# A change to a kernel

A Trainium2 kernel in Tile for eight cores. Each change is traced through the code before it is run; then its result is given, and at the end why.

## The inputs

From the reference program:

~~~python
kernel_name = 'mk_seq_preln_d1_jaxref_r4_23bb2a'
~~~

The reference program's inputs, by name, type and shape, before any split over the cores:

~~~text
L0_attn_x: bfloat16 [8, 512, 256]
L0_attn_Wq: bfloat16 [256, 256]
L0_attn_bq: bfloat16 [256]
L0_attn_Wk: bfloat16 [256, 256]
L0_attn_bk: bfloat16 [256]
L0_attn_Wv: bfloat16 [256, 256]
L0_attn_bv: bfloat16 [256]
L0_attn_Wo: bfloat16 [256, 256]
L0_attn_bo: bfloat16 [256]
L0_ffn_router_w: bfloat16 [256, 8]
L0_ffn_router_b: bfloat16 [8]
L0_ffn_w_c_fc: bfloat16 [8, 256, 1024]
L0_ffn_b_c_fc: bfloat16 [8, 1, 1024]
L0_ffn_w_gate: bfloat16 [8, 256, 1024]
L0_ffn_b_gate: bfloat16 [8, 1, 1024]
L0_ffn_w_c_proj: bfloat16 [8, 1024, 256]
L0_ffn_b_c_proj: bfloat16 [8, 1, 256]
~~~

## The kernel

This version passes the check below. Lines that stand in the diff are not repeated here, as marked.

~~~python
import numpy as np
import ml_dtypes
import concourse.bass as bass
import concourse.tile as tile
from concourse import mybir
from concourse.kernels.custom_comms.mesh import tile_mesh_allgather_device
BF = mybir.dt.bfloat16
F32 = mybir.dt.float32
U32 = mybir.dt.uint32
ACTF = mybir.ActivationFunctionType
ALU = mybir.AluOpType
NE = 8
CAP = 153
SL = 160
EPS = 1e-5
SHIFT = (34.0, 62.0, 70.0)
def input_shard_spec():
    return {"L0_attn_x": (("core_a", "core_b", "hbm"), None, None)}
def _tables():
    p = np.arange(128)
    ident = np.eye(128)
    perm = np.zeros((128, 128))
    perm[p, p ^ 1] = 1.0
    upper = (p[:, None] <= p[None, :]).astype(np.float64)
    ones = np.ones((128, 128))
    iota1 = np.tile(np.arange(1, SL + 1)[None, :], (128, 1))
    small = np.concatenate([ident, perm, upper, ones, iota1], axis=1)
    inv = 1.0 / (10000.0 ** (np.arange(0, 16, 2, dtype=np.float32) / 16.0))
    ang = np.arange(512, dtype=np.float32)[None, :] * inv[((p % 16) // 2)][:, None].astype(np.float32)
    sign = np.where(p % 2 == 0, -1.0, 1.0)[:, None]
# ... lines 31 to 37 stand in the diff
    PS = bass.MemoryType.PSUM
    x = ins["L0_attn_x"]
    out = outs[0]
    small_np, rope_np, f32_np = _tables()
    small_d = nc.inline_tensor(small_np, name="tab_small")
    rope_d = nc.inline_tensor(rope_np, name="tab_rope")
# ... lines 44 to 93 stand in the diff
        lg = kp.tile([128, 4, 8], F32, name="lg")
        mx8 = kp.tile([128, 4, 8], F32, name="mx8")
# ... lines 96 to 281 stand in the diff
                nc.vector.max_index(out=ix8[:, tb, :], in_max=mx8[:, tb, :], in_values=lg[:, tb, :])
                nc.vector.tensor_copy(out=ixf[:, tb, :], in_=ix8[:, tb, 0:2])
                for k in range(2):
                    nc.vector.tensor_scalar(out=oh[:, k, tb, :], in0=iota8, scalar1=ixf[:, tb, k:k + 1], scalar2=None,
# ... lines 286 to 302 stand in the diff
                tc.tile_pool(name="work", bufs=2, reuse_waits="tile") as work:
            pos = ps_a.tile([128, 8, 8], F32, tag="a", name="pos")
            ohf = oh[:].rearrange("p k t e -> p (k t) e")
            for b in range(7):
                nc.tensor.matmul(pos[:, b + 1:8, :], lhsT=ones, rhs=ohf[:, b:b + 1, :].to_broadcast([128, 7 - b, 8]),
                                 start=(b == 0), stop=False, skip_group_check=True)
            nc.tensor.matmul(pos[:].rearrange("p b e -> p (b e)"), lhsT=upper, rhs=ohf.rearrange("p b e -> p (b e)"),
                             start=False, stop=True, skip_group_check=True)
            sel = mp.tile([128, 2, 4, 8], F32, name="sel")
            q = mp.tile([128, 4, 8], F32, name="q")
            nc.vector.tensor_tensor(out=sel[:].rearrange("p k t e -> p (k t) e"), in0=pos[:], in1=ohf, op=ALU.mult)
            nc.vector.tensor_add(out=q[:], in0=sel[:, 0], in1=sel[:, 1])
            D = mp.tile([128, 4, 8, SL], BF, name="D")
            G = mp.tile([128, 4, 8, SL], BF, name="G")
            for e in range(NE):
                for tb in range(4):
                    nc.vector.tensor_scalar(out=D[:, tb, e, 0:CAP], in0=iota1[:, 0:CAP], scalar1=q[:, tb, e:e + 1],
                                            scalar2=None, op0=ALU.is_equal)
            qc = mp.tile([128, 4, 8], F32, name="qc")
            nc.gpsimd.tensor_scalar(out=qc[:], in0=q[:], scalar1=float(CAP), scalar2=None, op0=ALU.min)
            dd = mp.tile([128, 4], F32, name="dd")
            nc.gpsimd.tensor_sub(out=dd[:], in0=mx8[:, :, 1], in1=mx8[:, :, 0])
            e2 = mp.tile([128, 4], F32, name="e2")
            nc.scalar.activation(out=e2[:], in_=dd[:], func=ACTF.Exp)
            p1 = mp.tile([128, 4], F32, name="p1")
            nc.vector.tensor_scalar(out=p1[:], in0=e2[:], scalar1=1.0, scalar2=None, op0=ALU.add)
            nc.vector.reciprocal(out=p1[:], in_=p1[:])
            p2 = mp.tile([128, 4], F32, name="p2")
            nc.gpsimd.tensor_mul(out=p2[:], in0=e2[:], in1=p1[:])
            pa = mp.tile([128, 4, 8], F32, name="pa")
            pb = mp.tile([128, 4, 8], F32, name="pb")
            pe = mp.tile([128, 4, 8], F32, name="pe")
            nc.gpsimd.tensor_mul(out=pa[:], in0=oh[:, 0], in1=p1[:].unsqueeze(2).to_broadcast([128, 4, 8]))
            nc.gpsimd.tensor_mul(out=pb[:], in0=oh[:, 1], in1=p2[:].unsqueeze(2).to_broadcast([128, 4, 8]))
            nc.gpsimd.tensor_add(out=pe[:], in0=pa[:], in1=pb[:])
            peb = mp.tile([128, 4, 8], BF, name="peb")
            nc.gpsimd.tensor_copy(out=peb[:], in_=pe[:])
            for e in range(NE):
                for tb in range(4):
                    nc.gpsimd.tensor_scalar(out=G[:, tb, e, :], in0=iota1, scalar1=qc[:, tb, e:e + 1],
                                            scalar2=pe[:, tb, e:e + 1], op0=ALU.is_equal, op1=ALU.mult)
            act = [mp.tile([128, 8, SL], BF, name=f"act{e}") for e in range(NE)]
            for e in range(NE):
                nc.gpsimd.memset(act[e][:, :, CAP:SL], 0.0)
# ... lines 347 to 353 stand in the diff
                for cc in range(2):
                    ps = ps_a.tile([128, 2, CAP], F32, tag="a", name="ps_d")
                    for tb in range(4):
                        nc.tensor.matmul(ps[:], lhsT=xn2[:, tb, cc * 128:(cc + 1) * 128], rhs=D[:, tb, 2 * pr:2 * pr + 2, 0:CAP],
                                         start=(tb == 0), stop=(tb == 3))
                    nc.vector.tensor_copy(out=t[:, cc], in_=ps[:])
                return t
            def ffn(e, ein):
                u = work.tile([128, 8, CAP], F32, name="u")
                for hc in range(8):
                    hg = ps_hg.tile([128, 2, CAP], F32, name="hg")
                    for i, w in ((1, wg[e]), (0, wfc[e])):
                        for cc in range(2):
                            nc.tensor.matmul(hg[:, i, :], lhsT=w[:, cc, hc * 128:(hc + 1) * 128], rhs=ein[:, cc, e % 2, :],
                                             start=(cc == 0), stop=(cc == 1))
                    gs = work.tile([128, CAP], F32, name="gs", bufs=3)
                    nc.scalar.activation(out=gs[:], in_=hg[:, 1, :], func=ACTF.Identity,
                                         bias=bfg[:, 64 + e * 8 + hc:65 + e * 8 + hc], scale=1.0)
                    nc.vector.scalar_tensor_tensor(out=u[:, hc, :], in0=hg[:, 0, :], scalar=bfg[:, e * 8 + hc:e * 8 + hc + 1],
                                                   in1=gs[:], op0=ALU.add, op1=ALU.mult)
                    if hc % 4 == 3:
                        nc.scalar.activation(out=act[e][:, hc - 3:hc + 1, 0:CAP], in_=u[:, hc - 3:hc + 1, :], func=ACTF.Silu)
            def gtrans(e):
                pst = ps_a.tile([128, 512], BF, tag="a", name="ps_g")
                for tb in range(4):
                    nc.tensor.transpose(pst[:, tb * 128:(tb + 1) * 128], G[:, tb, e, 0:128], ident)
                nc.scalar.copy(out=GT[:, e, :], in_=pst[:])
            def gtrans_left(grp):
                pst = ps_a.tile([128, 512], BF, tag="a", name="ps_g")
                for tb in range(4):
                    t = work.tile([128, 4, 32], BF, name="gl")
                    nc.gpsimd.tensor_copy(out=t[:], in_=G[:, tb, 4 * grp:4 * grp + 4, 128:160])
                    nc.tensor.transpose(pst[:, tb * 128:(tb + 1) * 128], t[:].rearrange("p a b -> p (a b)"), ident)
                nc.scalar.copy(out=GTl[:, grp, :], in_=pst[:])
            def comb_start(half):
                cb = ps_c.tile([128, 4, 128], F32, tag=f"c{half}", name=f"comb{half}")
                comb[half] = cb
                for tb in range(4):
                    nc.tensor.matmul(cb[:, tb, :], lhsT=peT[:, tb * 128:(tb + 1) * 128], rhs=bproj[:, half * 128:(half + 1) * 128],
                                     start=(tb == 0), stop=False, skip_group_check=True)
            def combine(half, lhs, eo, last=False):
                for tb in range(4):
                    nc.tensor.matmul(comb[half][:, tb, :], lhsT=lhs[:, tb * 128:(tb + 1) * 128], rhs=eo[:],
                                     start=False, stop=last, skip_group_check=True)
            def proj(e, half):
                ps = ps_p.tile([128, 128], F32, tag="p", name="ps_p")
                for hc in range(8):
                    nc.tensor.matmul(ps[:], lhsT=act[e][:, hc, 0:128], rhs=wpj[e][:, hc, half * 128:(half + 1) * 128],
                                     start=(hc == 0), stop=(hc == 7))
                eo = work.tile([128, 128], BF, name="eo", bufs=3)
                nc.vector.tensor_copy(out=eo[:], in_=ps[:])
                combine(half, GT[:, e, :], eo)
            def proj_left(grp, half, last):
                ps = ps_p.tile([128, 128], F32, tag="p", name="ps_pl")
                for hc in range(8):
                    for j in range(4):
                        e = 4 * grp + j
                        nc.tensor.matmul(ps[32 * j:32 * j + 32, :], lhsT=act[e][:, hc, 128:160],
                                         rhs=wpj[e][:, hc, half * 128:(half + 1) * 128], start=(hc == 0), stop=(hc == 7),
                                         skip_group_check=True)
                eo = work.tile([128, 128], BF, name="eo", bufs=3)
# ... lines 415 to 422 stand in the diff
                if e % 2 == 1 and e < 7:
                    nxt = dispatch((e + 1) // 2)
                ffn(e, ein)
                if e == 0:
                    pst = ps_a.tile([8, 512], BF, tag="a", name="ps_pe")
                    for tb in range(4):
                        nc.tensor.transpose(pst[:, tb * 128:(tb + 1) * 128], peb[:, tb, :], ident)
                    nc.vector.tensor_copy(out=peT[:], in_=pst[:])
                    comb_start(0)
                    comb_start(1)
                gtrans(e)
                if e > 0:
                    proj(e - 1, 0)
                if e in (4, 7):
                    gtrans_left(0 if e == 4 else 1)
                if e == 4:
                    proj_left(0, 0, False)
                if nxt is not None:
                    ein = nxt
# ... lines 442 to 455 stand in the diff
~~~

## The check

Each version is built for the chip and then run in the instruction-level simulator with its race detector on. The run must end, and the outputs must be finite and agree with the reference within bounds. A version can fail by a data race, a semaphore race, a deadlock, NaN or inf, wrong values, a read of memory that it has not written, or a refusal by the build. The simulator fills memory that was never written with NaN and refuses most reads of bytes that still belong to an earlier tile. Tile gives a tile its slot at its first write; tiles of one tag take their slots in the order in which the code first writes them, while other ready work may be reordered; a deadlock over slots is found when the kernel is built.

## Change 1, to the kernel above

~~~diff
--- before.py
+++ after.py
@@ -31,7 +31,8 @@
     rope = np.concatenate([np.cos(ang), np.sin(ang) * sign], axis=1)
     f32 = np.concatenate(
         [np.tile(np.arange(8)[None, :], (128, 1)),
-         ((p // 16) % 2 == 0)[:, None], ((p // 16) % 2 == 1)[:, None], np.full((128, 1), -0.5), ident], axis=1)
+         ((p // 16) % 2 == 0)[:, None], ((p // 16) % 2 == 1)[:, None], np.full((128, 1), -0.5), ident,
+         -(p == 2)[:, None].astype(np.float64), np.zeros((128, 2))], axis=1)
     return (small.astype(ml_dtypes.bfloat16), rope.astype(np.float32), f32.astype(np.float32))
 def kernel(tc, ins, outs):
     nc = tc.nc
@@ -44,50 +45,39 @@
     f32_d = nc.inline_tensor(f32_np, name="tab_f32")
     with tc.tile_pool(name="wts", bufs=1) as wp, tc.tile_pool(name="keep", bufs=1) as kp:
         x_sb = kp.tile([128, 4, 256], BF, name="x_sb")
-        for tb in range(4):
-            nc.sync.dma_start(out=x_sb[:, tb, :], in_=x[0, tb * 128:(tb + 1) * 128, :])
         small = kp.tile([128, 4 * 128 + SL], BF, name="small")
+        wnat = kp.tile([128, 4, 2, 256], BF, name="wnat")
+        rope = kp.tile([128, 2, 512], F32, name="rope")
+        f32t = kp.tile([128, 142], F32, name="f32t")
+        rowsB = kp.tile([8, 128], BF, name="rowsB")
+        bo_row = kp.tile([1, 256], BF, name="bo_row")
+        rw = kp.tile([128, 2, 8], BF, name="rw")
+        rb_b = kp.tile([128, 8], BF, name="rb_b")
+        rowsA = kp.tile([128, 128], BF, name="rowsA")
+        bproj = kp.tile([8, 256], BF, name="bproj")
+        def wload(eng, i):
+            eng.dma_start(out=wnat[:, i, :, :], in_=ins["L0_attn_" + ["Wq", "Wk", "Wv", "Wo"][i]].rearrange("(a p) c -> p a c", p=128))
+        for i in range(2):
+            nc.sync.dma_start(out=x_sb[:, 2 * i:2 * i + 2, :], in_=x[0, 256 * i:256 * i + 256, :].rearrange("(a p) c -> p a c", p=128))
         nc.scalar.dma_start(out=small[:], in_=small_d[:, :])
+        wload(nc.scalar, 1)
+        wload(nc.sync, 0)
+        nc.gpsimd.dma_start(out=f32t[:], in_=f32_d[:, :])
+        for i, n in enumerate(["bq", "bk", "bv", "bo"]):
+            nc.gpsimd.dma_start(out=rowsB[2 * i:2 * i + 2, :], in_=ins["L0_attn_" + n].rearrange("(a p) -> a p", p=128))
+        nc.sync.dma_start(out=rope[:].rearrange("p a b -> p (a b)"), in_=rope_d[:, :])
+        wload(nc.scalar, 2)
+        wload(nc.sync, 3)
+        nc.gpsimd.dma_start(out=bo_row[:], in_=ins["L0_attn_bo"][:].unsqueeze(0))
+        nc.gpsimd.dma_start(out=rw[:], in_=ins["L0_ffn_router_w"].rearrange("(a p) e -> p a e", p=128))
+        nc.gpsimd.dma_start(out=rb_b[:], in_=ins["L0_ffn_router_b"][:].partition_broadcast(128))
         ident, perm = small[:, 0:128], small[:, 128:256]
         ident_perm = small[:, 0:256]
         upper, ones = small[:, 256:384], small[:, 384:512]
         iota1 = small[:, 512:512 + SL]
-        wnat = kp.tile([128, 4, 2, 256], BF, name="wnat")
-        for i, n in enumerate(["Wq", "Wk", "Wv", "Wo"]):
-            eng = nc.scalar if i % 2 == 0 else nc.sync
-            eng.dma_start(out=wnat[:, i, :, :], in_=ins["L0_attn_" + n].rearrange("(a p) c -> p a c", p=128))
-        rope = kp.tile([128, 2, 512], F32, name="rope")
-        nc.sync.dma_start(out=rope[:].rearrange("p a b -> p (a b)"), in_=rope_d[:, :])
-        f32t = kp.tile([128, 139], F32, name="f32t")
-        nc.gpsimd.dma_start(out=f32t[:], in_=f32_d[:, :])
         iota8 = f32t[:, 0:8]
         identf = f32t[:, 11:139]
-        rowsB = kp.tile([6, 128], BF, name="rowsB")
-        for i, n in enumerate(["bq", "bk", "bo"]):
-            nc.gpsimd.dma_start(out=rowsB[2 * i:2 * i + 2, :], in_=ins["L0_attn_" + n].rearrange("(a p) -> a p", p=128))
-        bv_b = kp.tile([128, 256], BF, name="bv_b")
-        nc.gpsimd.dma_start(out=bv_b[:], in_=ins["L0_attn_bv"][:].partition_broadcast(128))
-        bo_b = kp.tile([128, 256], BF, name="bo_b")
-        nc.gpsimd.dma_start(out=bo_b[:], in_=ins["L0_attn_bo"][:].partition_broadcast(128))
-        rw = kp.tile([128, 2, 8], BF, name="rw")
-        nc.gpsimd.dma_start(out=rw[:], in_=ins["L0_ffn_router_w"].rearrange("(a p) e -> p a e", p=128))
-        rb_b = kp.tile([128, 8], BF, name="rb_b")
-        nc.gpsimd.dma_start(out=rb_b[:], in_=ins["L0_ffn_router_b"][:].partition_broadcast(128))
-        rowsA = kp.tile([128, 128], BF, name="rowsA")
-        nc.gpsimd.dma_start(out=rowsA[0:64, :], in_=ins["L0_ffn_b_c_fc"].rearrange("e o (a p) -> (e o a) p", p=128))
-        nc.gpsimd.dma_start(out=rowsA[64:128, :], in_=ins["L0_ffn_b_gate"].rearrange("e o (a p) -> (e o a) p", p=128))
-        bproj = kp.tile([8, 256], BF, name="bproj")
-        nc.gpsimd.dma_start(out=bproj[:], in_=ins["L0_ffn_b_c_proj"].rearrange("e o c -> (e o) c"))
-        wfc, wg, wpj = [], [], []
-        for e in range(NE):
-            a = wp.tile([128, 2, 1024], BF, name=f"wfc{e}")
-            b = wp.tile([128, 2, 1024], BF, name=f"wg{e}")
-            c = wp.tile([128, 8, 256], BF, name=f"wpj{e}")
-            nc.sync.dma_start(out=a[:], in_=ins["L0_ffn_w_c_fc"][e].rearrange("(a p) h -> p a h", p=128))
-            nc.sync.dma_start(out=b[:], in_=ins["L0_ffn_w_gate"][e].rearrange("(a p) h -> p a h", p=128))
-            nc.sync.dma_start(out=c[:], in_=ins["L0_ffn_w_c_proj"][e].rearrange("(a p) c -> p a c", p=128))
-            wfc.append(a), wg.append(b), wpj.append(c)
-        xb = kp.tile([128, 4, 256], F32, name="xb")
+        onesrow = small[0:1, 384:512]
         x1 = kp.tile([128, 4, 256], F32, name="x1")
         xn2 = kp.tile([128, 4, 256], BF, name="xn2")
         oh = kp.tile([128, 2, 4, 8], BF, name="oh")
@@ -96,186 +86,260 @@
         ix8 = kp.tile([128, 4, 8], U32, name="ix8")
         ixf = kp.tile([128, 4, 2], F32, name="ixf")
         bfg = kp.tile([128, 128], F32, name="bfg")
-        rinv = kp.tile([128, 2, 2, 4, 4], F32, name="rinv")
-        with tc.tile_pool(name="attn_sb", bufs=1) as ap_, tc.tile_pool(name="awork", bufs=2) as awork, tc.tile_pool(name="ps_mm", bufs=2, space=PS) as ps_mm, \
-                tc.tile_pool(name="ps_sc", bufs=2, space=PS) as ps_sc, tc.tile_pool(name="ps_pv", bufs=2, space=PS) as ps_pv:
+        with tc.tile_pool(name="attn_sb", bufs=1) as ap_, tc.tile_pool(name="awork", bufs=2) as awork, \
+                tc.tile_pool(name="ps_sc", bufs=3, space=PS) as ps_sc, tc.tile_pool(name="ps_pv", bufs=1, space=PS) as ps_pv, \
+                tc.tile_pool(name="ps_mm", bufs=1, space=PS) as ps_mm:
+            def sc_tile(dt=F32):
+                return ps_sc.tile([128, 2, 512], dt, tag="sc", name="sc")
+            def mm_tile(dt=F32):
+                return ps_mm.tile([128, 512], dt, tag="mm", name="mm")
+            mv1 = ap_.tile([128, 4, 2], F32, name="mv1")
+            rstd1 = ap_.tile([128, 4], F32, name="rstd1")
+            for tb in range(4):
+                st = awork.tile([128, 6], F32, name="st", bufs=4)
+                nc.vector.bn_stats(out=st[:], in_=x_sb[:, tb, :])
+                nc.vector.bn_aggr(out=mv1[:, tb, :], in_=st[:])
+            ve = awork.tile([128, 4], F32, name="ve1")
+            nc.vector.tensor_scalar(out=ve[:], in0=mv1[:, :, 1], scalar1=EPS, scalar2=None, op0=ALU.add)
+            nc.gpsimd.tensor_tensor(out=rstd1[:], in0=ve[:], in1=f32t[:, 10:11].to_broadcast([128, 4]), op=ALU.pow)
+            st5 = ap_.tile([128, 4, 5], BF, name="st5")
+            nm1 = ap_.tile([128, 4], F32, name="nm1")
+            nc.vector.tensor_scalar(out=nm1[:], in0=mv1[:, :, 0], scalar1=-1.0, scalar2=None, op0=ALU.mult)
+            for j in (0, 2):
+                nc.vector.tensor_copy(out=st5[:, :, j], in_=nm1[:])
+            nc.vector.tensor_sub(out=st5[:, :, 1], in0=nm1[:], in1=st5[:, :, 0])
+            std1 = ap_.tile([128, 4], F32, name="std1")
+            nc.vector.tensor_mul(out=std1[:], in0=ve[:], in1=rstd1[:])
+            nc.vector.tensor_copy(out=st5[:, :, 3], in_=std1[:])
+            nc.vector.tensor_sub(out=st5[:, :, 4], in0=std1[:], in1=st5[:, :, 3])
+            xT = ap_.tile([128, 2, 512], BF, name="xT")
+            pst = sc_tile(BF)
+            for cc in range(2):
+                for tb in range(4):
+                    nc.tensor.transpose(pst[:, cc, tb * 128:(tb + 1) * 128], x_sb[:, tb, cc * 128:(cc + 1) * 128], ident)
+            nc.scalar.copy(out=xT[:], in_=pst[:])
             wqkT = ap_.tile([128, 2, 2, 2, 2, 128], BF, name="wqkT")
-            for w in range(2):
-                for cc in range(2):
-                    ps = ps_mm.tile([128, 512], F32, tag="mm", name="ps_w")
-                    for oc in range(2):
-                        nc.tensor.matmul(ps[:, oc * 256:(oc + 1) * 256], lhsT=wnat[:, w, oc, cc * 128:(cc + 1) * 128],
-                                         rhs=ident_perm, start=True, stop=True)
-                    nc.scalar.copy(out=wqkT[:, w, cc].rearrange("p a b c -> p (a b c)"), in_=ps[:])
-            wvT = ap_.tile([128, 2, 256], BF, name="wvT")
-            woT = ap_.tile([128, 2, 272], BF, name="woT")
-            for w, dst in ((2, wvT), (3, woT)):
-                ps = ps_mm.tile([128, 512], F32, tag="mm", name="ps_w")
+            for w in (1, 0):
+                ps = sc_tile()
                 for cc in range(2):
                     for oc in range(2):
-                        nc.tensor.matmul(ps[:, cc * 256 + oc * 128:cc * 256 + (oc + 1) * 128],
-                                         lhsT=wnat[:, w, oc, cc * 128:(cc + 1) * 128], rhs=ident, start=True, stop=True)
-                nc.vector.tensor_copy(out=dst[:, :, 0:256], in_=ps[:].rearrange("p (a b) -> p a b", a=2))
-            mv1 = ap_.tile([128, 4, 2], F32, name="mv1")
-            rstd1 = ap_.tile([128, 4], F32, name="rstd1")
-            xnT = ap_.tile([128, 2, 2, 512], BF, name="xnT")
-            xnf = ap_.tile([128, 4, 256], F32, name="xnf")
-            xnh = ap_.tile([128, 2, 4, 256], BF, name="xnh")
+                        nc.tensor.matmul(ps[:, cc, oc * 256:(oc + 1) * 256], lhsT=wnat[:, w, oc, cc * 128:(cc + 1) * 128],
+                                         rhs=ident_perm, start=True, stop=True)
+                dst = wqkT[:, w].rearrange("p c a b d -> p c (a b d)")
+                if w == 1:
+                    nc.scalar.copy(out=dst, in_=ps[:])
+                else:
+                    nc.vector.tensor_copy(out=dst, in_=ps[:])
+            psb = mm_tile()
+            nc.tensor.matmul(psb[:, 0:8], lhsT=rowsB[:], rhs=small[0:8, 0:8], start=True, stop=True)
+            bcol = ap_.tile([128, 8], BF, name="bcol")
+            nc.vector.tensor_copy(out=bcol[:], in_=psb[:, 0:8])
+            bl = ap_.tile([128, 6, 5], BF, name="bl")
+            nc.gpsimd.memset(bl[:], 0.0)
+            for j in (3, 4):
+                nc.gpsimd.tensor_copy(out=bl[:, :, j], in_=bcol[:, 0:6])
+            m5 = ap_.tile([128, 5], BF, name="m5")
+            nc.gpsimd.memset(m5[:, 0:3], 1.0)
+            nc.gpsimd.memset(m5[:, 3:5], 0.0)
+            wr = ap_.tile([5, 2, 512], BF, name="wr")
+            wrh = ap_.tile([5, 2, 512], BF, name="wrh")
+            psr = sc_tile()
+            for w in (1, 0):
+                for cc in range(2):
+                    nc.tensor.matmul(psr[0:5, w, :], lhsT=m5[:], rhs=wqkT[:, w, cc].rearrange("p a b d -> p (a b d)"),
+                                     start=(cc == 0), stop=False, skip_group_check=True)
+                for oc in range(2):
+                    nc.tensor.matmul(psr[0:5, w, oc * 256:(oc + 1) * 256], lhsT=bl[:, w * 2 + oc, :], rhs=ident_perm,
+                                     start=False, stop=(oc == 1), skip_group_check=True)
+            for w in (1, 0):
+                nc.scalar.copy(out=wrh[:, w, :], in_=psr[0:5, w, :])
+                nc.vector.scalar_tensor_tensor(out=wr[:, w, :], in0=wrh[:, w, :], scalar=f32t[0:5, 139:140], in1=psr[0:5, w, :],
+                                               op0=ALU.mult, op1=ALU.add)
+            xr = ap_.tile([5, 512], BF, name="xr")
+            psx = mm_tile(BF)
             for tb in range(4):
-                st = awork.tile([128, 6], F32, name="st")
-                nc.vector.bn_stats(out=st[:], in_=x_sb[:, tb, :])
-                nc.vector.bn_aggr(out=mv1[:, tb, :], in_=st[:])
-                ve = awork.tile([128, 1], F32, name="ve")
-                nc.vector.tensor_scalar(out=ve[:], in0=mv1[:, tb, 1:2], scalar1=EPS, scalar2=None, op0=ALU.add)
-                nc.gpsimd.tensor_tensor(out=rstd1[:, tb:tb + 1], in0=ve[:], in1=f32t[:, 10:11], op=ALU.pow)
-                nc.vector.tensor_scalar(out=xnf[:, tb, :], in0=x_sb[:, tb, :], scalar1=mv1[:, tb, 0:1],
-                                        scalar2=rstd1[:, tb:tb + 1], op0=ALU.subtract, op1=ALU.mult)
-                nc.scalar.copy(out=xnh[:, 0, tb, :], in_=xnf[:, tb, :])
-                nc.vector.tensor_sub(out=xnh[:, 1, tb, :], in0=xnf[:, tb, :], in1=xnh[:, 0, tb, :])
-            for hl in range(2):
-                for cc in range(2):
-                    pst = ps_mm.tile([128, 512], BF, tag="mm", name="ps_t")
-                    for tb in range(4):
-                        nc.tensor.transpose(pst[:, tb * 128:(tb + 1) * 128], xnh[:, hl, tb, cc * 128:(cc + 1) * 128], ident)
-                    if cc == 0:
-                        nc.scalar.copy(out=xnT[:, cc, hl, :], in_=pst[:])
-                    else:
-                        nc.vector.tensor_copy(out=xnT[:, cc, hl, :], in_=pst[:])
-            TERMS = [(0, 0), (1, 0), (0, 1), (1, 1)]
-            psb = ps_mm.tile([128, 512], F32, tag="mm", name="ps_b")
-            nc.tensor.matmul(psb[:, 0:6], lhsT=rowsB[:], rhs=small[0:6, 0:6], start=True, stop=True)
-            bcol = ap_.tile([128, 6], BF, name="bcol")
-            nc.vector.tensor_copy(out=bcol[:], in_=psb[:, 0:6])
-            bcf = ap_.tile([128, 8], F32, name="bcf")
-            nc.tensor.matmul(psb[:, 8:12], lhsT=perm, rhs=bcol[:, 0:4], start=True, stop=True)
-            nc.vector.tensor_copy(out=bcf[:, 0:4], in_=bcol[:, 0:4])
-            nc.vector.tensor_copy(out=bcf[:, 4:8], in_=psb[:, 8:12])
+                nc.tensor.transpose(psx[0:5, tb * 128:(tb + 1) * 128], st5[:, tb, :], ident)
+            nc.vector.tensor_copy(out=xr[:], in_=psx[0:5, :])
+            psc = sc_tile()
+            for tb in range(4):
+                nc.tensor.matmul(psc[:, 0, tb * 128:(tb + 1) * 128], lhsT=rstd1[:, tb:tb + 1].to_broadcast([128, 128]), rhs=identf,
+                                 start=True, stop=True)
+            roper = ap_.tile([128, 2, 512], F32, name="roper")
+            for v in range(2):
+                nc.vector.tensor_mul(out=roper[:, v, :], in0=rope[:, v, :], in1=psc[:, 0, :])
             qT = [ap_.tile([128, 512], F32, name=f"qT{c}") for c in range(2)]
             kT = [ap_.tile([128, 2, 512], F32, name=f"kT{c}") for c in range(2)]
             def qk_proj(c):
-                for w in range(2):
-                    ab = []
+                for w in (1, 0):
+                    ps = sc_tile()
                     for var in range(2):
-                        ps = ps_mm.tile([128, 512], F32, tag="mm", name="ps_qk")
-                        for n, (cc, hl) in enumerate(TERMS):
-                            nc.tensor.matmul(ps[:], lhsT=wqkT[:, w, cc, c, var, :], rhs=xnT[:, cc, hl, :],
-                                             start=(n == 0), stop=(n == 3))
-                        t = awork.tile([128, 512], F32, name=f"rope{var}")
-                        col = var * 4 + w * 2 + c
-                        nc.vector.scalar_tensor_tensor(out=t[:], in0=ps[:], scalar=bcf[:, col:col + 1],
-                                                       in1=rope[:, var, :], op0=ALU.add, op1=ALU.mult)
-                        ab.append(t)
+                        for cc in range(2):
+                            nc.tensor.matmul(ps[:, var, :], lhsT=wqkT[:, w, cc, c, var, :], rhs=xT[:, cc, :],
+                                             start=(cc == 0), stop=False)
+                        nc.tensor.matmul(ps[:, var, :], lhsT=wr[:, w, c * 256 + var * 128:c * 256 + var * 128 + 128], rhs=xr[:],
+                                         start=False, stop=True)
+                    t = awork.tile([128, 2, 512], F32, name="ropet")
+                    nc.vector.tensor_mul(out=t[:], in0=ps[:], in1=roper[:])
                     if w == 0:
-                        nc.vector.tensor_add(out=qT[c][:], in0=ab[0][:], in1=ab[1][:])
+                        nc.gpsimd.tensor_add(out=qT[c][:], in0=t[:, 0], in1=t[:, 1])
                     else:
-                        kr = awork.tile([128, 512], F32, name="kr")
-                        nc.vector.tensor_add(out=kr[:], in0=ab[0][:], in1=ab[1][:])
-                        for par in range(2):
-                            nc.vector.tensor_scalar(out=kT[c][:, par, :], in0=kr[:], scalar1=f32t[:, 8 + par:9 + par],
-                                                    scalar2=None, op0=ALU.mult)
+                        kr = awork.tile([128, 512], F32, name="kr", bufs=1)
+                        nc.vector.tensor_add(out=kr[:], in0=t[:, 0], in1=t[:, 1])
+                        nc.scalar.activation(out=kT[c][:, 0, :], in_=kr[:], func=ACTF.Copy, scale=f32t[:, 8:9])
+                        nc.vector.tensor_scalar(out=kT[c][:, 1, :], in0=kr[:], scalar1=f32t[:, 9:10],
+                                                scalar2=None, op0=ALU.mult)
             qk_proj(0)
+            wvT = ap_.tile([128, 2, 256], BF, name="wvT")
+            woT = ap_.tile([128, 2, 272], BF, name="woT")
+            ps = sc_tile()
+            for cc in range(2):
+                for oc in range(2):
+                    nc.tensor.matmul(ps[:, 0, cc * 256 + oc * 128:cc * 256 + (oc + 1) * 128],
+                                     lhsT=wnat[:, 2, oc, cc * 128:(cc + 1) * 128], rhs=ident, start=True, stop=True)
+                    nc.tensor.matmul(ps[:, 1, cc * 256 + oc * 128:cc * 256 + (oc + 1) * 128],
+                                     lhsT=wnat[:, 3, oc, cc * 128:(cc + 1) * 128].rearrange("p (g q d) -> p q g d", g=4, q=2),
+                                     rhs=ident, start=True, stop=True)
+            nc.scalar.copy(out=wvT[:], in_=ps[:, 0].rearrange("p (a b) -> p a b", a=2))
+            nc.scalar.copy(out=woT[:, :, 0:256], in_=ps[:, 1].rearrange("p (a b) -> p a b", a=2))
+            psv = mm_tile()
+            for cc in range(2):
+                nc.tensor.matmul(psv[0:5, 0:256], lhsT=m5[:], rhs=wvT[:, cc, :], start=(cc == 0), stop=False, skip_group_check=True)
+            for oc in range(2):
+                nc.tensor.matmul(psv[0:5, oc * 128:(oc + 1) * 128], lhsT=bl[:, 4 + oc, :], rhs=ident,
+                                 start=False, stop=(oc == 1), skip_group_check=True)
+            wrv = ap_.tile([5, 2, 256], BF, name="wrv")
+            nc.scalar.copy(out=wrv[:, 1, :], in_=psv[0:5, 0:256])
+            nc.vector.scalar_tensor_tensor(out=wrv[:, 0, :], in0=wrv[:, 1, :], scalar=f32t[0:5, 139:140], in1=psv[0:5, 0:256],
+                                           op0=ALU.mult, op1=ALU.add)
             va = ap_.tile([128, 4, 16, 32], F32, name="va")
             nc.gpsimd.memset(va[:, :, :, 16:17], 1.0)
             nc.gpsimd.memset(va[:, :, :, 17:32], 0.0)
+            ps = sc_tile()
             for tb in range(4):
-                ps = ps_mm.tile([128, 512], F32, tag="mm", name="ps_v")
-                for n, (cc, hl) in enumerate(TERMS):
-                    nc.tensor.matmul(ps[:, 0:256], lhsT=xnT[:, cc, hl, tb * 128:(tb + 1) * 128], rhs=wvT[:, cc, :],
-                                     start=(n == 0), stop=(n == 3))
-                nc.vector.tensor_tensor(out=va[:, tb, :, 0:16], in0=ps[:, 0:256].rearrange("p (h d) -> p h d", d=16),
-                                        in1=bv_b[:].rearrange("p (h d) -> p h d", d=16), op=ALU.add)
-            qk_proj(1)
+                pv_ = ps[:, tb // 2, (tb % 2) * 256:(tb % 2 + 1) * 256]
+                for cc in range(2):
+                    nc.tensor.matmul(pv_, lhsT=xT[:, cc, tb * 128:(tb + 1) * 128], rhs=wvT[:, cc, :], start=(cc == 0), stop=False)
+                nc.tensor.matmul(pv_, lhsT=xr[:, tb * 128:(tb + 1) * 128], rhs=wrv[:, 0, :], start=False, stop=True)
+            for tb in range(4):
+                pv_ = ps[:, tb // 2, (tb % 2) * 256:(tb % 2 + 1) * 256]
+                nc.scalar.activation(out=va[:, tb, :, 0:16], in_=pv_.rearrange("p (h d) -> p h d", d=16), func=ACTF.Copy,
+                                     scale=rstd1[:, tb:tb + 1])
             bo_rep = ap_.tile([128, 2, 128], BF, name="bo_rep")
+            nc.gpsimd.tensor_copy(out=bo_rep[:], in_=bcol[:, 6:8].unsqueeze(2).to_broadcast([128, 2, 128]))
+            psr2 = mm_tile()
             for cc in range(2):
-                nc.gpsimd.tensor_copy(out=bo_rep[:, cc, :], in_=bcol[:, 4 + cc:5 + cc].to_broadcast([128, 128]))
-            psr = ps_mm.tile([128, 512], F32, tag="mm", name="ps_r")
-            for cc in range(2):
-                nc.tensor.matmul(psr[:, 0:8], lhsT=ones, rhs=rw[:, cc, :], start=(cc == 0), stop=(cc == 1))
-            for cc in range(2):
-                nc.tensor.matmul(psr[:, 8:16], lhsT=bo_rep[:, cc, :], rhs=rw[:, cc, :], start=(cc == 0), stop=(cc == 1))
+                nc.tensor.matmul(psr2[:, 0:8], lhsT=ones, rhs=rw[:, cc, :], start=(cc == 0), stop=(cc == 1))
             for oc in range(2):
                 for cc in range(2):
-                    nc.tensor.matmul(psr[:, 16 + oc * 8:24 + oc * 8], lhsT=wnat[:, 3, cc, oc * 128:(oc + 1) * 128],
+                    nc.tensor.matmul(psr2[:, 16 + oc * 8:24 + oc * 8],
+                                     lhsT=wnat[:, 3, cc, oc * 128:(oc + 1) * 128].rearrange("p (g q d) -> p q g d", g=4, q=2),
                                      rhs=rw[:, cc, :], start=(cc == 0), stop=(cc == 1))
-            for tb in range(4):
-                for n, (cc, hl) in enumerate(TERMS):
-                    nc.tensor.matmul(psr[:, 32 + tb * 8:40 + tb * 8], lhsT=xnT[:, cc, hl, tb * 128:(tb + 1) * 128],
-                                     rhs=rw[:, cc, :], start=(n == 0), stop=(n == 3))
-            sbo = ap_.tile([128, 2, 8], F32, name="sbo")
-            nc.vector.tensor_copy(out=sbo[:].rearrange("p a b -> p (a b)"), in_=psr[:, 0:16])
-            w2v = psr[:, 16:32].rearrange("p (a b) -> p a b", a=2)
+            nsw = ap_.tile([128, 8], F32, name="nsw")
+            nc.vector.tensor_scalar(out=nsw[:], in0=psr2[:, 0:8], scalar1=-1.0, scalar2=None, op0=ALU.mult)
+            w2v = psr2[:, 16:32].rearrange("p (a b) -> p a b", a=2)
             nc.vector.tensor_copy(out=woT[:, :, 256:264], in_=w2v)
             nc.vector.tensor_sub(out=woT[:, :, 264:272], in0=w2v, in1=woT[:, :, 256:264])
-            std1 = ap_.tile([128, 4], F32, name="std1")
-            nc.vector.scalar_tensor_tensor(out=std1[:], in0=mv1[:, :, 1], scalar=EPS, in1=rstd1[:], op0=ALU.add, op1=ALU.mult)
-            r0 = ap_.tile([128, 4, 8], F32, name="r0")
-            for tb in range(4):
-                tmp = awork.tile([128, 8], F32, name="r0t")
-                nc.vector.scalar_tensor_tensor(out=tmp[:], in0=psr[:, 32 + tb * 8:40 + tb * 8], scalar=std1[:, tb:tb + 1],
-                                               in1=sbo[:, 1, :], op0=ALU.mult, op1=ALU.add)
-                nc.vector.scalar_tensor_tensor(out=r0[:, tb, :], in0=sbo[:, 0, :], scalar=mv1[:, tb, 0:1],
-                                               in1=tmp[:], op0=ALU.mult, op1=ALU.add)
-                nc.gpsimd.tensor_add(out=xb[:, tb, :], in0=x_sb[:, tb, :], in1=bo_b[:])
-            attn = ap_.tile([128, 4, 256], F32, name="attn")
-            attnT = ap_.tile([128, 2, 2, 512], BF, name="attnT")
+            qk_proj(1)
+            nc.gpsimd.dma_start(out=rowsA[0:64, :], in_=ins["L0_ffn_b_c_fc"].rearrange("e o (a p) -> (e o a) p", p=128))
+            nc.gpsimd.dma_start(out=rowsA[64:128, :], in_=ins["L0_ffn_b_gate"].rearrange("e o (a p) -> (e o a) p", p=128))
+            nc.gpsimd.dma_start(out=bproj[:], in_=ins["L0_ffn_b_c_proj"].rearrange("e o c -> (e o) c"))
+            wfc, wg, wpj = [], [], []
+            for e in range(NE):
+                a = wp.tile([128, 2, 1024], BF, name=f"wfc{e}")
+                b = wp.tile([128, 2, 1024], BF, name=f"wg{e}")
+                c = wp.tile([128, 8, 256], BF, name=f"wpj{e}")
+                nc.sync.dma_start(out=a[:], in_=ins["L0_ffn_w_c_fc"][e].rearrange("(a p) h -> p a h", p=128))
+                nc.sync.dma_start(out=b[:], in_=ins["L0_ffn_w_gate"][e].rearrange("(a p) h -> p a h", p=128))
+                nc.sync.dma_start(out=c[:], in_=ins["L0_ffn_w_c_proj"][e].rearrange("(a p) c -> p a c", p=128))
+                wfc.append(a), wg.append(b), wpj.append(c)
             mv2 = ap_.tile([128, 4, 2], F32, name="mv2")
             rstd2 = ap_.tile([128, 4], F32, name="rstd2")
-            def attention(c, par):
-                pv = ps_pv.tile([128, 512], F32, name="pv")
-                for kb in (3, 2, 1, 0):
-                    n = 512 - 128 * kb
-                    for gp in range(2):
-                        sc = ps_sc.tile([128, 2, 512], F32, name="sc")
-                        pt = awork.tile([128, 2, 512], F32, name="pt", bufs=4)
-                        for b in range(2):
-                            g = 2 * gp + b
-                            nc.tensor.matmul(sc[:, b, 0:n], lhsT=kT[c][32 * g:32 * g + 32, par, kb * 128:(kb + 1) * 128],
-                                             rhs=qT[c][32 * g:32 * g + 32, kb * 128:512], start=True, stop=True)
-                        for lo, hi, sh in (((0, 16, SHIFT[0]), (16, 128, SHIFT[1]), (128, 512, SHIFT[2])) if kb == 0
-                                           else ((0, n, SHIFT[2]),)):
-                            nc.scalar.activation(out=pt[:, :, lo:hi], in_=sc[:, :, lo:hi], func=ACTF.Exp, scale=0.25, bias=-sh)
-                        dv = pt[:, :, 0:128]
-                        nc.gpsimd.affine_select(out=dv, in_=dv, pattern=[[0, 2], [1, 128]], compare_op=ALU.is_ge,
-                                                fill=0.0, base=0, channel_multiplier=-1)
-                        for b in range(2):
-                            g = 2 * gp + b
-                            nc.tensor.matmul(pv[32 * g:32 * g + 32, kb * 128:512], lhsT=va[:, kb, c * 8 + 2 * g + par, :],
-                                             rhs=pt[:, b, 0:n], start=(kb == 3), stop=(kb == 0), skip_group_check=True)
-                u = awork.tile([128, 512], F32, name="ut")
-                nc.scalar.copy(out=u[:], in_=pv[:])
-                pst = ps_mm.tile([128, 4, 4, 32], F32, tag="mm", name="ps_n")
-                for qb in range(4):
-                    nc.tensor.transpose(pst[:, qb].rearrange("p g d -> p (g d)"), u[:, qb * 128:(qb + 1) * 128], identf)
-                ri = rinv[:, c, par]
-                nc.vector.reciprocal(out=ri, in_=pst[:, :, :, 16])
-                ov = attn[:, :, c * 128:(c + 1) * 128].rearrange("p t (g q d) -> p t g q d", g=4, q=2)[:, :, :, par, :]
-                nc.vector.tensor_tensor(out=ov, in0=pst[:, :, :, 0:16], in1=ri.unsqueeze(3).to_broadcast([128, 4, 4, 16]),
-                                        op=ALU.mult)
-            def attn_transpose(c):
-                pst = ps_mm.tile([128, 512], F32, tag="mm", name="ps_t")
-                for qb in range(4):
-                    nc.tensor.transpose(pst[:, qb * 128:(qb + 1) * 128], attn[:, qb, c * 128:(c + 1) * 128], identf)
-                nc.scalar.copy(out=attnT[:, c, 0, :], in_=pst[:])
-                nc.vector.tensor_sub(out=attnT[:, c, 1, :], in0=pst[:], in1=attnT[:, c, 0, :])
-            def post(tb):
-                ps = ps_mm.tile([128, 512], F32, tag="mm", name="ps_o")
+            rinv = ap_.tile([128, 4, 16], F32, name="rinv")
+            TERMS = [(0, 0), (1, 0), (0, 1), (1, 1)]
+            pvt, ut, pts, scs = {}, {}, {}, {}
+            def scores(qb, u):
+                c, par = divmod(u, 2)
+                tiles = [sc_tile(), sc_tile()]
+                for kb in range(qb + 1):
+                    for g in range(4):
+                        nc.tensor.matmul(tiles[g // 2][:, g % 2, kb * 128:(kb + 1) * 128],
+                                         lhsT=kT[c][32 * g:32 * g + 32, par, kb * 128:(kb + 1) * 128],
+                                         rhs=qT[c][32 * g:32 * g + 32, qb * 128:(qb + 1) * 128], start=True, stop=True)
+                scs[qb, u] = tiles
+            def softmax_exp(qb, u):
+                n = (qb + 1) * 128
+                out_ = []
+                for sc in scs.pop((qb, u)):
+                    pt = awork.tile([128, 2, 512], F32, name="pt", bufs=4)
+                    for lo, hi, sh in (((0, 16, SHIFT[0]), (16, 128, SHIFT[1])) if qb == 0 else ((0, n, SHIFT[2]),)):
+                        nc.scalar.activation(out=pt[:, :, lo:hi], in_=sc[:, :, lo:hi], func=ACTF.Exp, scale=0.25, bias=-sh)
+                    dv = pt[:, :, qb * 128:n]
+                    nc.gpsimd.affine_select(out=dv, in_=dv, pattern=[[0, 2], [1, 128]], compare_op=ALU.is_ge,
+                                            fill=0.0, base=0, channel_multiplier=-1)
+                    out_.append(pt)
+                pts[qb, u] = out_
+            def pvmul(qb, u):
+                c, par = divmod(u, 2)
+                if u == 0:
+                    pvt[qb] = ps_pv.tile([128, 4, 128], F32, tag="pv", name="pv")
+                    ut[qb] = awork.tile([128, 4, 128], F32, name="ut")
+                pt = pts.pop((qb, u))
+                for kb in range(qb + 1):
+                    for g in range(4):
+                        nc.tensor.matmul(pvt[qb][32 * g:32 * g + 32, u, :], lhsT=va[:, kb, c * 8 + 2 * g + par, :],
+                                         rhs=pt[g // 2][:, g % 2, kb * 128:(kb + 1) * 128], start=(kb == 0), stop=(kb == qb),
+                                         skip_group_check=True)
+                nc.vector.tensor_copy(out=ut[qb][:, u, :], in_=pvt[qb][:, u, :])
+            post_state = {}
+            def post1(tb):
+                ps = mm_tile()
+                pv = ps[:].rearrange("p (u g d) -> p u g d", u=4, g=4)
+                for u in range(4):
+                    nc.tensor.transpose(pv[:, u].rearrange("p g d -> p (g d)"), ut[tb][:, u, :], identf)
+                ri = rinv[:, tb, :].rearrange("p (u g) -> p u g", u=4)
+                nc.vector.reciprocal(out=ri, in_=pv[:, :, :, 16])
+                af = awork.tile([128, 4, 4, 16], F32, name="af")
+                ah = awork.tile([128, 2, 256], BF, name="ah")
+                nc.vector.tensor_tensor(out=af[:], in0=pv[:, :, :, 0:16], in1=ri.unsqueeze(3).to_broadcast([128, 4, 4, 16]), op=ALU.mult)
+                aff = af[:].rearrange("p u g d -> p (u g d)")
+                nc.vector.tensor_copy(out=ah[:, 0, :], in_=aff)
+                nc.vector.tensor_sub(out=ah[:, 1, :], in0=aff, in1=ah[:, 0, :])
+                post_state[tb] = ah
+            def post2(tb):
+                ps = mm_tile(BF)
+                ah = post_state[tb]
+                for hl in range(2):
+                    for c in range(2):
+                        nc.tensor.transpose(ps[:, (hl * 2 + c) * 128:(hl * 2 + c + 1) * 128], ah[:, hl, c * 128:(c + 1) * 128], ident)
+                at = awork.tile([128, 2, 2, 128], BF, name="at")
+                nc.vector.tensor_copy(out=at[:].rearrange("p a b t -> p (a b t)"), in_=ps[:])
+                post_state[tb] = at
+            def post3(tb):
+                at = post_state[tb]
+                ps = mm_tile()
+                tsl = slice(tb * 128, (tb + 1) * 128)
+                kw = dict(stop=False, skip_group_check=True)
+                nc.tensor.matmul(ps[:, 0:256], lhsT=ident, rhs=x_sb[:, tb, :], start=True, **kw)
+                nc.tensor.matmul(ps[:, 0:256], lhsT=onesrow, rhs=bo_row[:], start=False, **kw)
+                for cc in range(2):
+                    nc.tensor.matmul(ps[:, 256:264], lhsT=xT[:, cc, tsl], rhs=rw[:, cc, :], start=False, **kw)
+                    nc.tensor.matmul(ps[:, 256:264], lhsT=bo_rep[:, cc, :], rhs=rw[:, cc, :], start=False, **kw)
                 for n, (cc, hl) in enumerate(TERMS):
-                    nc.tensor.matmul(ps[:, 0:272], lhsT=attnT[:, cc, hl, tb * 128:(tb + 1) * 128], rhs=woT[:, cc, :],
-                                     start=(n == 0), stop=(n == 3))
-                nc.vector.tensor_add(out=x1[:, tb, :], in0=ps[:, 0:256], in1=xb[:, tb, :])
-                st = awork.tile([128, 6], F32, name="st")
-                nc.vector.bn_stats(out=st[:], in_=x1[:, tb, :])
+                    nc.tensor.matmul(ps[:, 256:264], lhsT=at[:, hl, cc, :], rhs=woT[:, cc, 264:272], start=False, **kw)
+                    nc.tensor.matmul(ps[:, 0:264], lhsT=at[:, hl, cc, :], rhs=woT[:, cc, 0:264], start=False, stop=(n == 3),
+                                     skip_group_check=True)
+                st = awork.tile([128, 6], F32, name="st", bufs=4)
+                nc.vector.bn_stats(out=st[:], in_=ps[:, 0:256])
                 nc.vector.bn_aggr(out=mv2[:, tb, :], in_=st[:])
                 ve = awork.tile([128, 1], F32, name="ve")
                 nc.vector.tensor_scalar(out=ve[:], in0=mv2[:, tb, 1:2], scalar1=EPS, scalar2=None, op0=ALU.add)
                 nc.gpsimd.tensor_tensor(out=rstd2[:, tb:tb + 1], in0=ve[:], in1=f32t[:, 10:11], op=ALU.pow)
-                t0 = awork.tile([128, 8], F32, name="lt0")
                 t1 = awork.tile([128, 8], F32, name="lt1")
-                nc.vector.tensor_add(out=t0[:], in0=ps[:, 256:264], in1=r0[:, tb, :])
-                nc.vector.tensor_add(out=t0[:], in0=ps[:, 264:272], in1=t0[:])
-                nm = awork.tile([128, 1], F32, name="nm")
-                nc.vector.tensor_scalar(out=nm[:], in0=mv2[:, tb, 0:1], scalar1=-1.0, scalar2=None, op0=ALU.mult)
-                nc.vector.scalar_tensor_tensor(out=t1[:], in0=sbo[:, 0, :], scalar=nm[:], in1=t0[:], op0=ALU.mult, op1=ALU.add)
+                nc.vector.scalar_tensor_tensor(out=t1[:], in0=nsw[:], scalar=mv2[:, tb, 0:1], in1=ps[:, 256:264], op0=ALU.mult, op1=ALU.add)
+                if tb == 0:
+                    nc.scalar.copy(out=x1[:, tb, :], in_=ps[:, 0:256])
+                else:
+                    nc.vector.tensor_copy(out=x1[:, tb, :], in_=ps[:, 0:256])
                 nc.vector.scalar_tensor_tensor(out=lg[:, tb, :], in0=t1[:], scalar=rstd2[:, tb:tb + 1], in1=rb_b[:],
                                                op0=ALU.mult, op1=ALU.add)
                 nc.vector.max(out=mx8[:, tb, :], in_=lg[:, tb, :])
@@ -286,17 +350,21 @@
                                             op0=ALU.is_equal)
                 nc.gpsimd.tensor_scalar(out=xn2[:, tb, :], in0=x1[:, tb, :], scalar1=mv2[:, tb, 0:1],
                                         scalar2=rstd2[:, tb:tb + 1], op0=ALU.subtract, op1=ALU.mult)
-            for par in range(2):
-                attention(0, par)
-            attn_transpose(0)
-            psf = ps_mm.tile([128, 512], F32, tag="mm", name="ps_f")
-            nc.tensor.matmul(psf[:, 0:128], lhsT=rowsA[:], rhs=ident, start=True, stop=True)
-            nc.vector.tensor_copy(out=bfg[:], in_=psf[:, 0:128])
-            for par in range(2):
-                attention(1, par)
-            attn_transpose(1)
-            for tb in range(4):
-                post(tb)
+            steps = [(qb, u) for qb in (3, 2, 1, 0) for u in range(4)]
+            scores(*steps[0])
+            for i, (qb, u) in enumerate(steps):
+                softmax_exp(qb, u)
+                if i + 1 < len(steps):
+                    scores(*steps[i + 1])
+                pvmul(qb, u)
+                if qb < 3 and u < 3:
+                    (post1, post2, post3)[u](qb + 1)
+            post1(0)
+            psf = sc_tile()
+            nc.tensor.matmul(psf[:, 0, 0:128], lhsT=rowsA[:], rhs=ident, start=True, stop=True)
+            post2(0)
+            post3(0)
+            nc.scalar.copy(out=bfg[:], in_=psf[:, 0, 0:128])
         with tc.tile_pool(name="moe", bufs=1, reuse_waits="tile") as mp, tc.tile_pool(name="ps_a", bufs=1, space=PS, reuse_waits="tile") as ps_a, \
                 tc.tile_pool(name="ps_hg", bufs=3, space=PS, reuse_waits="tile") as ps_hg, tc.tile_pool(name="ps_p", bufs=2, space=PS, reuse_waits="tile") as ps_p, \
                 tc.tile_pool(name="ps_c", bufs=1, space=PS, reuse_waits="tile") as ps_c, \
@@ -347,7 +415,7 @@
             GT = mp.tile([128, 8, 512], BF, name="GT")
             GTl = mp.tile([128, 2, 512], BF, name="GTl")
             peT = mp.tile([8, 512], BF, name="peT")
-            outsb = mp.tile([128, 4, 256], BF, name="outsb")
+            outsb = [mp.tile([128, 4, 128], BF, name=f"outsb{h}") for h in range(2)]
             comb = {}
             def dispatch(pr):
                 t = work.tile([128, 2, 2, CAP], BF, name="einp")
@@ -415,8 +483,15 @@
                 nc.vector.tensor_copy(out=eo[:], in_=ps[:])
                 combine(half, GTl[:, grp, :], eo, last)
             def finish(half):
-                nc.vector.tensor_add(out=outsb[:, :, half * 128:(half + 1) * 128], in0=comb[half][:],
+                nc.vector.tensor_add(out=outsb[half][:], in0=comb[half][:],
                                      in1=x1[:, :, half * 128:(half + 1) * 128])
+            every = [mp.tile([128, 8, 512], BF, name=f"every{h}") for h in range(2)]
+            def send(half):
+                tile_mesh_allgather_device(tc, every[half][:], outsb[half][:].rearrange("p a b -> p (a b)"), "R p f -> S p R f",
+                                           replica_groups=[list(range(8))])
+                for r in range(8):
+                    nc.sync.dma_start(out=out[r, :, half * 128:(half + 1) * 128].rearrange("(a p) c -> p a c", p=128),
+                                      in_=every[half][:, r, :].rearrange("p (a c) -> p a c", a=4))
             ein = dispatch(0)
             for e in range(NE):
                 nxt = None
@@ -442,14 +517,10 @@
             proj(7, 0)
             proj_left(1, 0, True)
             finish(0)
+            send(0)
             for e in range(NE):
                 proj(e, 1)
             proj_left(0, 1, False)
             proj_left(1, 1, True)
             finish(1)
-            every = mp.tile([128, 8, 1024], BF, name="every")
-            tile_mesh_allgather_device(tc, every[:], outsb[:].rearrange("p a b -> p (a b)"), "R p f -> S p R f",
-                                       replica_groups=[list(range(8))])
-            for r in range(8):
-                nc.sync.dma_start(out=out[r].rearrange("(a p) c -> p a c", p=128),
-                                  in_=every[:, r, :].rearrange("p (a c) -> p a c", a=4))
+            send(1)
~~~

### Trace

1. The diff, hunk by hunk.
   - `_tables`: three columns are appended to the f32 table.
   - Loads: reordered. `rowsB` grows to 8 rows, `bo_row` is new, and `bv_b`, `bo_b` and `xb` go.
   - Attention pools: `sc` has 3 slots, `pv` 1 and `mm` 1. LayerNorm is folded into q, k and v through `st5`, `xr`, `wr`, `wrv` and `roper`.
   - Attention loop: by query block, with `scores`, `softmax_exp`, `pvmul` and `post1..3`.
   - MoE tail: `outsb` and `every` are split by half, and `send(half)` runs twice.

2. Table width. 8 + 2 + 1 + 128 = 139, plus 1 + 2 = 142, which equals `f32t = kp.tile([128, 142]`. `identf = f32t[:, 11:139]` still holds. Column 139 is -1 at partition 2 and -0 elsewhere, because the minus applies after `.astype`. Closed.

3. PSUM space. `sc_tile` in F32 is 2*512*4 = 4096 bytes, two banks, and three slots take six. `pv` is 4*128*4 = 2048 bytes, one bank. `mm` is 2048 bytes, one bank. The total is exactly 8. The bf16 variants fit in the same slots: `pst` is 2048 bytes, one bank.

4. SBUF. In the second phase the split tiles sum as before: `every` 2*8192 = 16384 bytes and `outsb` 2*1024. The keep pool loses `xb` (4096), `bv_b` and `bo_b` (512 each) and `rinv`, and gains 512 for `bo_row`. The first phase drops `xnf`, `xnh`, `xnT`, `attn` and `attnT` (4096 bytes each for `xnf`, `xnh`, `xnT`, `attn` and `attnT`) and adds `roper` (4096) and small rows. There is no net growth in the second phase.

5. Does the folded LayerNorm give the same q and k? `st5` holds nm hi, nm lo, nm hi, std hi, std lo. `m5` is 1 in columns 0..2, and `bl` holds biases in columns 3, 4. So `psr[0:5]` has rows sumW three times and b twice. `wr = wrh * mask + psr` leaves rows 0, 1, 3, 4 as bf16(psr) and makes row 2 the residue psr - bf16(psr). The sum with `xr` is nm*sumW + std*b to hi/lo accuracy. `roper` multiplies by rstd per token: lhsT is rstd along k, rhs the identity, so out[m,n] = rstd[n]. The result is rstd*(Wx - mean*sumW) + b, the old value.

6. Indices of `wr`. The bias matmul writes `oc * 256:(oc + 1) * 256` from `ident_perm`, giving plain then swapped copies. The reader takes `c * 256 + var * 128`. `bcol` columns are bq, bq, bk, bk, bv, bv, bo, bo. `w * 2 + oc`, `4 + oc` and `bcol[:, 6:8]` pick the right ones.

7. Accumulation flags in `psr`. For each w, cc = 0 starts over a full bank, cc = 1 adds, and both bias matmuls add with their bits set. w = 1 and w = 0 lie in different banks. In `psv`, 0:256 is started once and both halves then add. Closed.

8. Operand legality. `nc.vector.tensor_mul(out=t[:], in0=ps[:], in1=roper[:])` has one PSUM input. GpSimd's `qT` add reads `t` in SBUF. In `wr`, in0 is SBUF and in1 PSUM. Every GpSimd operand is SBUF: `bcol`, `kr`'s neighbours, `pt`, `x1`. ACT `Copy` takes `scale=f32t[:, 8:9]`; the Trainium skill (ScalarE: Activation LUTs) allows a scale as a [128,1] pointer operand. The builder's own handling of Copy is not visible, so some doubt remains. PSUM writes of 2-byte data are transposes only, in unit step and of even width 128.

9. V. `ps[:, tb // 2, (tb % 2) * 256...]` puts tb 0, 1 in bank 0. Group tb=0 finishes its three matmuls before tb=1 starts, so cleared bits harm no open group. ACT then scales by rstd per token partition. Columns 16:32 of `va` come from memsets, so all of `va` is written.

10. Head order. `af` is flat as u, g, d with u = 2c + par, so channel c*128 + par*64 + g*16 + d. `woT` uses `"p (g q d) -> p q g d"`, putting in-channel (2g+q)*16+d at q*64 + g*16 + d. The two agree, and `w2v` uses the same permutation. The stationary pattern has three free dims, which fits 4-D with the partition.

11. Scores. Do two row tiles write one bank? Group g reads partitions 32g, so it is row tile g; its output is `tiles[g // 2][:, g % 2, ...]`. g=0 and 1 are banks 0 and 1 of the first tile, g=2 and 3 those of the second. Each bank sees one row tile for all kb. This avoids the collision that the Trainium skill (PSUM) reports for different row tiles in one bank.

12. Softmax. For qb=3, n = 512 and all columns take shift 70. For qb=0, columns 0:16 and 16:128 take 34 and 62. A query has one shift over all its keys, as before. The mask covers columns `qb * 128:n`, the diagonal block, keeping q - k >= 0. Columns 0:n are all written before `pvmul` reads up to kb = qb.

13. `pvmul`. For u=0, qb=3: kb=0 starts in four separate quadrants, and kb=1..3 add. When u=1 starts, it clears the bits of u=0, which is already complete; data stays for the vector copy. Tile serialises that copy against later PE writes in the bank.

14. Slots and order. Unit 0 takes sc slots A, B; unit 1 takes C and A, A after ACT read it; no PE result needed for that exp depends on unit 1. `pt` has 4 slots, two per unit, released by `pvmul`. `ut` has 2: `ut[1]` is first written after `post1(3)`, which reads `ut[3]`. `pvt[2]` waits for the last copy of `pvt[3]`, already emitted. `mm` is a strict chain post1, post2, post3, each freed by vector or ACT reads. `psf` is an sc tile whose inputs come by DMA alone. No cycle appears.

15. `post3`. The identity matmul starts on 0:256 and clears the whole bank's bits. 256:264 is first hit by xT*rw with start False, so it overwrites rather than adding to old data; later matmuls accumulate. `ps[:, 0:264]` then adds to both parts. Columns 256:264 hold x1*rw with x, bo and attention hi/lo. `nsw * mean` gives minus mean*sum(rw). Logits match the old formula. Every quadrant is covered, since M = 128. `x1` is written for each tb, by ACT at 0 and by vector otherwise, before `xn2` reads it.

16. The two sends. `outsb[0]` is complete after `finish(0)`, and `send(0)` reads only that tile, so `finish(1)` does not overwrite data in flight. `every[0]` and `every[1]` are distinct. Output columns `half * 128:(half + 1) * 128` are disjoint, and (a c) with a=4, c=128 matches 512. All cores issue send 0 before send 1. Whether two calls of the helper share semaphores or a receive handshake is not printed, so this cannot be closed from the lines. No DMA transposes overlap the remote writes in the printed code.

17. Weighing. Arithmetic, banks, slots and initialisation close. The riskiest new access is the `ps[:, 256:264]` accumulation with start False, closed by the `start=True` identity matmul that clears the bank first. What remains is the twice-called helper and the builder's acceptance of Copy with a pointer scale. The forecast is a pass.

Verdict before the run: it passes the check (chance of passing: 75 in 100).

### Result

The version was refused by the build.

~~~text
AssertionError: matmul: the stationary operand (lhsT) lowers to [[2048, 128], [16, 2], [32, 4], [1, 16]], which must be a [K, M] pattern with exactly one free dimension (got 4 dims including the partition dim); slice or rearrange lhsT so its free dims merge (the compiler back end: "RHS AP can only have one free dimension")
~~~

## Trying a fix

The message refuses a stationary operand with three free dimensions; exactly one is allowed. Its partition step 2048 is 4 * 2 * 256, the row of `wnat`. The view `"p (g q d) -> p q g d"` of 128 channels gives q as [16, 2], g as [32, 4] and d as [1, 16], which cannot merge. The change put this view on the `wnat[:, 3, oc, ...]` operand for `woT`, the first such matmul, and again on the `wnat[:, 3, cc, ...]` operand for `psr2`. Step 10 wrongly took a 4-D fit as enough. A repair can supply the same channel order in contiguous columns. The order becomes the output partition, so evacuation cannot change it; permuting the weights in SBUF once serves both matmuls and leaves the attention layout alone.

~~~diff
--- before.py
+++ after.py
@@ -192,4 +192,9 @@
             wvT = ap_.tile([128, 2, 256], BF, name="wvT")
             woT = ap_.tile([128, 2, 272], BF, name="woT")
+            wop = ap_.tile([128, 2, 256], BF, name="wop")
+            for oc in range(2):
+                for cc in range(2):
+                    nc.gpsimd.tensor_copy(out=wop[:, oc, cc * 128:(cc + 1) * 128].rearrange("p (q g d) -> p q g d", q=2, g=4),
+                                          in_=wnat[:, 3, oc, cc * 128:(cc + 1) * 128].rearrange("p (g q d) -> p q g d", g=4, q=2))
             ps = sc_tile()
             for cc in range(2):
@@ -198,5 +203,5 @@
                                      lhsT=wnat[:, 2, oc, cc * 128:(cc + 1) * 128], rhs=ident, start=True, stop=True)
                     nc.tensor.matmul(ps[:, 1, cc * 256 + oc * 128:cc * 256 + (oc + 1) * 128],
-                                     lhsT=wnat[:, 3, oc, cc * 128:(cc + 1) * 128].rearrange("p (g q d) -> p q g d", g=4, q=2),
+                                     lhsT=wop[:, oc, cc * 128:(cc + 1) * 128],
                                      rhs=ident, start=True, stop=True)
             nc.scalar.copy(out=wvT[:], in_=ps[:, 0].rearrange("p (a b) -> p a b", a=2))
@@ -233,5 +238,5 @@
                 for cc in range(2):
                     nc.tensor.matmul(psr2[:, 16 + oc * 8:24 + oc * 8],
-                                     lhsT=wnat[:, 3, cc, oc * 128:(oc + 1) * 128].rearrange("p (g q d) -> p q g d", g=4, q=2),
+                                     lhsT=wop[:, cc, oc * 128:(oc + 1) * 128],
                                      rhs=rw[:, cc, :], start=(cc == 0), stop=(cc == 1))
             nsw = ap_.tile([128, 8], F32, name="nsw")
~~~

Both stationary operands become 128 contiguous columns of `wop`, one free dimension, with column q*64 + g*16 + d holding the channel that `af` uses. Four bf16 copies write all of `wop`, each with three free dimensions on both sides. The tile adds 1024 bytes per partition, less than the dropped attention tiles free. Faults hidden behind the refusal remain possible: the pointer scale on Copy, and the two calls of the gather helper. Chance of passing: 77 in 100.

The patched version passed the check.

The run confirms that contiguous `wop` operands meet the build's rule and that the channel order still gives values within bounds; the patched version was not run on a chip. The patch cures the fault for the check and keeps the change whole, at the price of four GpSimd copies and 1024 bytes per partition. Another place to mend is the vector multiply that writes `af`: it could store the natural channel order, with one multiply for each c, since q and c do not merge in that order and a single view would need four free dimensions.

## Why change 1 failed

The message itself gives the rule: a matmul's `lhsT` must be a [K, M] pattern with exactly one free dimension, after dims that can merge have merged. Before the change the `woT` and router matmuls took plain 128-column slices of `wnat`, and the attention output was stored in natural channel order through the view `ov`, so no weight operand needed a permutation.

On a chip. The build refuses this version, so no program exists and nothing reaches a chip.

The trace in hindsight. Step 10 met the deciding operand and went wrong. Its check that the permutation agrees with `af` is correct arithmetic, but it then closed legality with "The stationary pattern has three free dims, which fits 4-D with the partition." That applied the general 4-D tensor form to a matmul's weight operand. Step 8, on operand legality, looked at the vector, GpSimd and ACT operands and at the PSUM writes of the transposes, and left out TensorE's stationary operands. Step 17 then left this operand off its list of what remained open.

Printed code pointed at the danger: every other printed stationary operand has a single free dimension, and `gtrans_left` first copies a multi-dim slice of `G` into `t` and then passes `t[:].rearrange("p a b -> p (a b)")`. The patched version prepares `wop` in the same manner.

Two smaller points do not bear on the result. Step 17 kept its doubt for `ACTF.Copy` with a pointer scale and the two sends, which was fair from the printed lines; the patched version keeps both and passes. Step 4 names its five dropped tiles twice, though 4096 bytes each is right, and its first-phase additions leave out `xT` (2048 bytes) and `af`, `ah` and `at` (1024 bytes each, in two slots).

To carry over. When a change rearranges a matmul's `lhsT`, lower the slice to its step and count pairs and confirm that the free dims merge into one; a permutation that does not merge belongs elsewhere, such as a contiguous copy of the weights made beforehand or the output view of the vector instruction that prepares the other data.
